# A change to a kernel

A Trainium2 kernel in raw Bass. Each change is traced through the code before it is run; then its result is given, and at the end why.

## The inputs

From the reference program:

~~~python
kernel_name = 'mk_seq_postln_d1_jaxref_r4_5ff36b'
~~~

The reference program's inputs, by name, type and shape:

~~~text
L0_attn_x: float32 [8, 512, 256]
L0_attn_W_disp: float32 [256, 256]
L0_attn_W_val: float32 [256, 256]
L0_attn_rel_pos_emb: float32 [64, 16]
L0_attn_strain_fused_w: float32 [32, 16]
L0_attn_strain_fused_b: float32 [32]
L0_attn_pos_proj_w: float32 [16, 16]
L0_attn_bond_out_w: float32 [1, 16]
L0_attn_damage_out_w: float32 [1, 16]
L0_attn_damage_out_b: float32 [1]
L0_attn_c_proj_w: float32 [256, 256]
L0_ffn_W1: float32 [1024, 256]
L0_ffn_b1: float32 [1024]
L0_ffn_W2: float32 [256, 1024]
L0_ffn_b2: float32 [256]
~~~

## The kernel

This version passes the check below. Parts that the changes do not touch are left out, as marked.

~~~python
import concourse.bass as bass
from concourse import mybir
from concourse.alu_op_type import AluOpType as ALU
from contextlib import ExitStack
ACT = mybir.ActivationFunctionType
AX_X = mybir.AxisListType.X
F32 = mybir.dt.float32
P = 128
B, T, C = 8, 512, 256
NH, HS, BD = 16, 16, 16
W = 64
FF = 4 * C
EPS = 1e-5
HPG = P // (2 * BD)
HG = NH // HPG
CC = C // P
TB = T // P
KB = T // W
MS = W // 4
SLOTS = 8
BAND = 2 * W
VW = HS + 1
FC = FF // P
HALF = 2 * P
LEAD = 6
TANH, COMBINE, MASK, MAXIMUM, EXP = 5, 7, 9, 10, 15
VALUES = 9
BANDS, STRIDE = 21, 6
TURN_O = (31, 37, 43, 47)
PROJECT = (32, 38, 44, 48)
TURN0, TURN1 = 45, 59
HIDDEN = (46, 49, 50, 51, 61, 62, 63, 64)
FEED = (53, 54, 66, 68)
NEXT_G = (55, 56, 57, 57)
G_ORDER = (2, 3, 0, 1)
HIDDEN_BANK = (1, 0, 1, 0, 0, 1, 0, 1)
FEED_BANK = (1, 0, 0, 1)
MAGIC = 1.5 * 2.0 ** 23
MASKED = -1e30
POOL_SLOTS = frozenset(w for w in range(W) if w % 4 != 3)
def on_pool(w):
    return sum(1 for v in range(w) if v in POOL_SLOTS)
NP_ = on_pool(W)
def first_token(w):
    return W - 4 - 4 * (w // 4)
def post_ln_block(nc, xT, x_rows, w_disp, w_valT, relT, strain_wT, strain_b, pos_wT, bond_w, damage_w,
                  damage_b, c_projT, w1T, b1, w2T, b2, out):
    scratch = nc.dram_tensor("band_scratch", (KB, W, NH * BAND), F32, kind="Internal").ap()
    with ExitStack() as ctx:
        def sb(name, *shape):
            return ctx.enter_context(nc.sbuf_tensor(name, list(shape), F32))
        def sem(name):
            return ctx.enter_context(nc.semaphore(name))
        ring = sb("ring", P, SLOTS, HG, T)
        G = sb("G", P, HG, W + T)
# ... lines 56 to 58 left out
        L = sb("L", P, TB * HG, 2, W, HPG)
        E_ = sb("E_", P, TB, NH, W)
# ... lines 61 to 65 left out
        xt = sb("xt", P, TB, C)
        x1T = sb("x1T", P, CC, HALF)
        hT = sb("hT", P, FC, HALF)
        mx = sb("mx", P, TB * NH)
# ... lines 70 to 95 left out
        def ps(name):
            return ctx.enter_context(nc.psum_tensor(name, [P, 512], F32))
        lg_ps = [ps("lg_ps0"), ps("lg_ps1")]
        lt_ps = ps("lt_ps")
        G_ps = ctx.enter_context(nc.psum_tensor("G_ps", [P, 2, T], F32))
# ... lines 101 to 108 left out
        xg_in, xv_in, xt_in = sem("xg_in"), sem("xv_in"), sem("xt_in")
        g_full, g_evac = sem("g_full"), sem("g_evac")
# ... lines 111 to 114 left out
        tanh_done, logit_done, masked = sem("tanh_done"), sem("logit_done"), sem("masked")
        max_done, sub_done, exp_done = sem("max_done"), sem("sub_done"), sem("exp_done")
        skew_out = [sem(f"skew_out{i}") for i in range(TB)]
# ... lines 118 to 122 left out
        cp_full, sum_done, stat_done = sem("cp_full"), sem("sum_done"), sem("stat_done")
        aggr_done, ve_done, rstd_done = sem("aggr_done"), sem("ve_done"), sem("rstd_done")
        norm_done = sem("norm_done")
        xt_full, xt_evac, b2_added = sem("xt_full"), sem("xt_evac"), sem("b2_added")
        h_full, h_gelu = sem("h_full"), sem("h_gelu")
        f2_full = sem("f2_full")
        stored = sem("stored")
        def wait(eng, s, n):
            if not isinstance(n, int) or n > 0:
                eng.wait_ge(s, n)
        def batches(eng, body):
            body(0, main=True, post=False, late=False, ahead=True)
            body(1, main=True, post=True, late=False, ahead=True)
            with eng.Fori(2, B - 1) as j:
                body(j, main=True, post=True, late=True, ahead=True)
            body(B - 1, main=True, post=True, late=True, ahead=False)
            body(B, main=False, post=True, late=True, ahead=False)
            body(B + 1, main=False, post=False, late=True, ahead=False)
        def due(j, step, at, post, late):
            if post and step == at:
                return j - 1
            if late and step == at - W:
                return j - 2
            return None
        block = ctx.enter_context(nc.Block())
        @block.sync
        def _(sp):
            def load(dst, src, s):
                sp.dma_start(dst, src).then_inc(s, 16)
            load(wd, w_disp.rearrange("(g p) c -> p g c", p=64), loads_a)
            load(xg[:], xT[0].rearrange("(c p) t -> p c t", p=P), xg_in)
            load(rel, relT, loads_a)
            sp.wait_ge(zeros_done, 1)
            for h in range(HPG):
                load(bdiag[16 * h:16 * h + 16, 32 * h:32 * h + 32], strain_wT, loads_a)
# ... lines 158 to 170 left out
            load(w2[:], w2T.rearrange("(c p) n -> p c n", p=P), loads_c)
            sp.wait_ge(zeros_done, 2)
            ez = E_[:, :, :, :].rearrange("p a b c -> p (a b c)")
            zdst = scratch.rearrange("k r n -> (k r) n").rearrange("(a p) n -> p a n", p=P)
            for a in range(2):
                sp.dma_start(zdst[:, 2 * a:2 * a + 2, :], ez.rearrange("p (a n) -> p a n", a=2)).then_inc(scratch_zero, 16)
            def body(j, main, post, late, ahead):
                if ahead:
                    wait(sp, g_full, 4 * j + 4)
                    load(xg[:], xT[bass.ds(j + 1, 1)].rearrange("a (c p) t -> p (a c) t", p=P), xg_in)
                if not (post or late):
                    sp.wait_ge(scratch_zero, 32)
                if post:
                    wait(sp, v_full, 4 * j - 4)
                    load(xv[:, :, W:W + T], xT[bass.ds(j - 1, 1)].rearrange("a (c p) t -> p (a c) t", p=P), xv_in)
                if late:
                    wait(sp, norm_done, 8 * j - 8)
                    load(out[bass.ds(j - 2, 1)].rearrange("a (n p) c -> p (a n) c", p=P), xt[:], stored)
                if post:
                    wait(sp, stored, 16 * j - 16)
                    load(xt[:], x_rows[bass.ds(j - 1, 1)].rearrange("a (n p) c -> p (a n) c", p=P), xt_in)
                    sp.wait_ge(scratch_zero, 32)
                    wait(sp, pv_done, 16 * j - 16)
                    for tb in range(TB):
                        wait(sp, exp_done, 4 * j - 4 + tb + 1)
                        for half in range(2):
                            src = E_[64 * half:64 * half + 64, tb, :, :]
                            dst = bass.AP(tensor=scratch.tensor, offset=(2 * tb + half) * W * NH * BAND + 1,
                                          ap=[[NH * BAND + 1, W], [BAND, NH], [1, W]])
                            sp.dma_start(dst, src).then_inc(skew_out[tb], 16)
                    for n in range(TB * HG):
                        tb, hg = n // HG, n % HG
                        if hg == 0:
                            sp.wait_ge(scratch_zero, 32)
                            wait(sp, skew_out[tb], 32 * j)
                        wait(sp, pt_full, 16 * j - 16 + max(n - 3, 0))
                        src = scratch[2 * tb:2 * tb + 2, :, hg * HPG * BAND:(hg + 1) * HPG * BAND]
                        load(band[:, n % 4, :, :].rearrange("p h n -> p (h n)"),
                             src.rearrange("k r n -> (k r) n"), band_in[n % 4])
            batches(sp, body)
            sp.wait_ge(stored, 16 * B)
        @block.scalar
        def _(act):
            act.wait_ge(loads_b, 80)
            nc.scalar.mul(dbias[:, 1:2], dbias[:, 0:1], 0.5).then_inc(prep_done, 1)
            act.wait_ge(loads_c, 32)
            nc.scalar.activation(wtmp, w1[:].rearrange("p a b -> p (a b)"), ACT.Abs,
                                 accum_out=tern[:, 0:1]).then_inc(tern_sum, 1)
            act.wait_ge(tern_sum, 1)
            nc.scalar.activation(wtmp, w2[:].rearrange("p a b -> p (a b)"), ACT.Abs,
                                 accum_out=tern[:, 1:2]).then_inc(tern_sum, 1)
            def gelu(j, w):
                v = ring[:, w % SLOTS, :, first_token(w):T]
                wait(act, diff_pool, NP_ * j + on_pool(w + 1))
                wait(act, diff_dve, W * j + w + 1)
                nc.scalar.activation(v, v, ACT.Gelu, bias=posb[:, w:w + 1]).then_inc(gelu_done, 1)
            def logits_out(j, m):
                wait(act, slot_used, W * j + 4 * m + 4)
                wait(act, lt_full, 16 * j + m - 1)
                nc.scalar.copy(lg_sb[:, m % 2, :], lg_ps[m % 2][:]).then_inc(lg_evac, 1)
            def hidden_gelu(j, n):
                wait(act, h_full, 8 * j + n + 1)
                if n == 4:
                    wait(act, f2_full, 4 * j + 2)
                if n == 0:
                    wait(act, f2_full, 4 * j)
                for i in range(2):
                    f = 2 * (n % 4) + i
                    ins = nc.scalar.activation(hT[:, f, :], ms_ps[HIDDEN_BANK[n]][:, i * HALF:(i + 1) * HALF],
                                               ACT.Gelu, bias=b1_sb[:, f:f + 1])
                ins.then_inc(h_gelu, 1)
            def body(j, main, post, late, ahead):
                for step in range(W):
                    if main:
                        gelu(j, step)
                    if post and step == 0:
                        logits_out(j - 1, MS - 1)
                    if main and step % 4 == 0 and step:
                        logits_out(j, step // 4 - 1)
                    if post and step == TANH:
                        wait(act, lt_evac, 16 * j)
                        nc.scalar.activation(L[:, :, 1, :, :], L[:, :, 1, :, :], ACT.Tanh,
                                             bias=dbias[:, 1:2], scale=0.5).then_inc(tanh_done, 1)
                    if post and step == EXP:
                        wait(act, sub_done, 1 * j)
                        for tb in range(TB):
                            e = E_[:, tb, :, :].rearrange("p b c -> p (b c)")
                            nc.scalar.activation(e, e, ACT.Exp).then_inc(exp_done, 1)
                    for n in range(8):
                        if (b := due(j, step, HIDDEN[n] + 1, post, late)) is not None:
                            hidden_gelu(b, n)
            act.wait_ge(prep_done, 5)
            act.wait_ge(pos_made, 2)
            batches(act, body)
        def strain_operands(w, hg):
            k, lo = W - 1 - w, first_token(w)
            now = G[:, hg:hg + 2, W + lo:W + T] if hg else G_ps[:, :, lo:T]
            return ring[:, w % SLOTS, hg:hg + 2, lo:T], G[:, hg:hg + 2, W + lo - k:W + T - k], now
        @block.gpsimd
        def _(pool):
            nc.gpsimd.memset(ones[:], 1.0).then_inc(tern_step, 1)
            pool.wait_ge(tern_step, 1)
            nc.gpsimd.affine_select(out=ident[:], in_=ones[:], pattern=[[-1, P]], compare_op=ALU.is_equal, fill=0.0,
                                    base=0, channel_multiplier=1).then_inc(prep_done, 1)
            nc.gpsimd.memset(mask[:], 0.0).then_inc(tern_step, 1)
            pool.wait_ge(tern_step, 2)
            nc.gpsimd.affine_select(out=mask[:], in_=mask[:], pattern=[[1, W]], compare_op=ALU.is_ge, fill=MASKED,
                                    base=1 - W, channel_multiplier=1).then_inc(prep_done, 1)
            nc.gpsimd.memset(minus_half[:], -0.5).then_inc(prep_done, 1)
            nc.gpsimd.memset(V1[:, :, :, HS:VW], 1.0).then_inc(prep_done, 1)
            pool.wait_ge(prep_done, 5)
            def strain(j, w):
                if w in POOL_SLOTS:
                    wait(pool, g_evac, 4 * j + 4)
                    wait(pool, slot_used, 64 * j + w - SLOTS + 1)
                    out_w, past, now = strain_operands(w, 2)
                    nc.gpsimd.tensor_tensor(out_w, past, now, ALU.subtract).then_inc(diff_pool, 1)
            def rstd_of(j, n):
                wait(pool, ve_done, 8 * j + n + 1)
                nc.gpsimd.tensor_tensor(rstd[:, n:n + 1], ve[:, n:n + 1], minus_half[:], ALU.pow).then_inc(rstd_done, 1)
            def add_b2(j, half):
                wait(pool, xt_full, 2 * j + half + 1)
                for n in range(2):
                    ins = nc.gpsimd.tensor_tensor(xt[:, 2 * half + n, :], xt[:, 2 * half + n, :], b2_sb[:], ALU.add)
                ins.then_inc(b2_added, 1)
            def body(j, main, post, late, ahead):
                for step in range(W):
                    if main and step < W - LEAD:
                        strain(j, step + LEAD)
                    if ahead and step >= W - LEAD:
                        strain(j + 1, step + LEAD - W)
                    if post and step == MASK:
                        wait(pool, logit_done, 1 * j)
                        nc.gpsimd.tensor_tensor(E_[:, 0, :, :], E_[:, 0, :, :],
                                                mask[:].unsqueeze(1).to_broadcast([P, NH, W]),
                                                ALU.add).then_inc(masked, 1)
                    for tb in range(TB):
                        if post and step == PROJECT[tb] + 1:
                            rstd_of(j - 1, tb)
                    for half, turn in ((0, TURN0), (1, TURN1)):
                        if (b := due(j, step, turn + 1, post, late)) is not None:
                            add_b2(b, half)
                    for n in range(TB):
                        if (b := due(j, step, FEED[n] + 2, post, late)) is not None:
                            rstd_of(b, TB + n)
            pool.wait_ge(pos_made, 2)
            for w in range(LEAD):
                strain(0, w)
            batches(pool, body)
        @block.vector
        def _(dve):
            for z in (ring[0:64, 1, 0, 0:P], ring[0:16, 1, 1, 0:P], wlog[:]):
                ins = nc.vector.memset(z, 0.0)
            ins.then_inc(zeros_done, 1)
            nc.vector.memset(E_[:], 0.0).then_inc(zeros_done, 1)
            for z in (G[:, :, 0:W], xv[:, :, 0:W], lg_ps[0][:], lg_ps[1][:]):
                ins = nc.vector.memset(z, 0.0)
# ... lines 328 to 332 left out
            dve.wait_ge(pos_made, 1)
            nc.vector.tensor_scalar(posb[:], lt_ps[:, 0:W], sbias[:, 0:1], None, ALU.add).then_inc(pos_made, 1)
            def ternary():
                def step(ins):
                    steps[0] += 1
                    ins.then_inc(tern_step, 1)
                    dve.wait_ge(tern_step, steps[0])
                steps = [2]
                dve.wait_ge(tern_tot, 1)
                step(nc.vector.tensor_scalar(tern[:, 2:4], o_ps[:, 0:2], 1.0 / (FF * C), 1e-8, ALU.mult, ALU.max))
                step(nc.vector.reciprocal(tern[:, 4:6], tern[:, 2:4]))
                for n, wt in enumerate((w1, w2)):
                    v = wt[:].rearrange("p a b -> p (a b)")
                    r = wtmp
                    step(nc.vector.tensor_scalar(r, v, tern[:, 4 + n:5 + n], MAGIC, ALU.mult, ALU.add))
                    step(nc.vector.tensor_scalar(r, r, MAGIC, 1.0, ALU.subtract, ALU.min))
                    step(nc.vector.scalar_tensor_tensor(out=r, in0=r, scalar=-1.0, in1=v, op0=ALU.max, op1=ALU.subtract))
                    step(nc.vector.tensor_tensor(v, v, r, ALU.add))
                nc.vector.tensor_copy(tern[:, 6:7], tern[:, 4:5]).then_inc(tern_done, 1)
            def g_copy(j):
                for n, hg in enumerate(G_ORDER):
                    wait(dve, g_full, 4 * j + n + 1)
                    if n == 0:
                        wait(dve, diff_pool, NP_ * j)
                        wait(dve, diff_dve, W * j)
                    nc.vector.tensor_copy(G[:, hg, W:W + T], g_ps[hg]).then_inc(g_evac, 1)
                wait(dve, g_evac, 4 * j + 4)
            def strain(j, w):
                wait(dve, slot_used, 64 * j + w - SLOTS + 1)
                for hg in (0,) if w in POOL_SLOTS else (0, 2):
                    out_w, past, now = strain_operands(w, hg)
                    ins = nc.vector.tensor_tensor(out_w, past, now, ALU.subtract)
                ins.then_inc(diff_dve, 1)
            def logits_turned(j, m):
                wait(dve, lt_full, 16 * j + m + 1)
                if m == 0:
                    wait(dve, logit_done, 1 * j)
                nc.vector.tensor_copy(L[:, :, :, 4 * m:4 * m + 4, :].rearrange("p g y w h -> p g y (w h)"),
                                      lt_ps[:].rearrange("p (g y r) -> p g y r", g=TB * HG, y=2)).then_inc(lt_evac, 1)
            e_rows = E_[:].rearrange("p a b c -> p (a b) c")
            def combine(j):
                wait(dve, tanh_done, 1 * j)
                for tb in range(TB):
                    wait(dve, skew_out[tb], 32 * j - 32)
                for h in range(HPG):
                    ins = nc.vector.scalar_tensor_tensor(
                        out=E_[:].rearrange("p a (g h) w -> p (a g) h w", h=HPG)[:, :, h, :], in0=L[:, :, 1, :, h],
                        scalar=-5.0, in1=L[:, :, 0, :, h], op0=ALU.mult, op1=ALU.add)
                ins.then_inc(logit_done, 1)
            def maximum(j):
                wait(dve, masked, 1 * j)
                nc.vector.tensor_reduce(mx[:], e_rows, AX_X, ALU.max).then_inc(max_done, 1)
            def less_maximum(j):
                wait(dve, max_done, 1 * j)
                nc.vector.tensor_tensor(e_rows, e_rows, mx[:].unsqueeze(2).to_broadcast([P, TB * NH, W]),
                                        ALU.subtract).then_inc(sub_done, 1)
            def values_out(j, n):
                wait(dve, v_full, 4 * j + n + 1)
                nc.vector.tensor_copy(V1[:, 2 * n:2 * n + 2, :, 0:HS].rearrange("p k h d -> p (k h) d"),
                                      ms_ps[n % 2][:].rearrange("p (k d) -> p k d", d=HS)).then_inc(v_evac, 1)
            def band_turned(j, n):
                wait(dve, pt_full, 16 * j + n + 1)
                wait(dve, pv_done, 16 * j + max(n - 1, 0))
                nc.vector.tensor_copy(pt_sb[:, n % 2, :, :].rearrange("p h t -> p (h t)"),
                                      ms_ps[n % 2][:]).then_inc(pt_evac, 1)
            def attention_out(j, tb):
                o = o_ps[:, 0:NH * VW].rearrange("p (h d) -> p h d", d=VW)
                wait(dve, pv_done, 16 * j + 4 * tb + 4)
                nc.vector.reciprocal(rden[:, tb % 2, :], o[:, :, HS]).then_inc(den_done, 1)
                wait(dve, den_done, 4 * j + tb + 1)
                wait(dve, ot_full, 4 * j + max(tb - 1, 0))
                nc.vector.tensor_tensor(o_sb[:, tb % 2, :].rearrange("p (h d) -> p h d", d=HS), o[:, :, 0:HS],
                                        rden[:, tb % 2, :].unsqueeze(2).to_broadcast([P, NH, HS]),
                                        ALU.mult).then_inc(o_norm, 1)
            def attention_turned(j, tb):
                wait(dve, ot_full, 4 * j + tb + 1)
                wait(dve, cp_full, 4 * j + max(tb - 1, 0))
                nc.vector.tensor_copy(oT_sb[:, tb % 2, :, :].rearrange("p c t -> p (c t)"),
                                      ms_ps[0][:, 0:CC * P]).then_inc(ot_evac, 1)
            def sum_and_stats(j, n, arrived, value):
                row = xt[:, n % TB, :]
                product = ms_ps[1 if n < TB else FEED_BANK[n - TB]][:, 0:C]
                wait(dve, arrived, value)
                nc.vector.tensor_tensor(row, product, row, ALU.add).then_inc(sum_done, 1)
                wait(dve, sum_done, 8 * j + n + 1)
                nc.vector.bn_stats(stats[:, n, :], row).then_inc(stat_done, 1)
                dve.wait_ge(zeros_done, 3)
                wait(dve, stat_done, 8 * j + n + 1)
                nc.vector.bn_aggr(mv[:, n, :], stats[:, n, :]).then_inc(aggr_done, 1)
                wait(dve, aggr_done, 8 * j + n + 1)
                nc.vector.tensor_scalar(ve[:, n:n + 1], mv[:, n, 1:2], EPS, None, ALU.add).then_inc(ve_done, 1)
            def normalise(j, n):
                wait(dve, rstd_done, 8 * j + n + 1)
                nc.vector.tensor_scalar(xt[:, n % TB, :], xt[:, n % TB, :], mv[:, n, 0:1], rstd[:, n:n + 1],
                                        ALU.subtract, ALU.mult).then_inc(norm_done, 1)
            def tokens_turned(j, half):
                wait(dve, xt_full, 2 * j + half + 1)
                if half:
                    wait(dve, h_full, 8 * j + 4)
                else:
                    wait(dve, h_full, 8 * j)
                nc.vector.tensor_copy(x1T[:].rearrange("p c (n t) -> p n c t", n=2),
                                      ms_ps[half][:].rearrange("p (n c t) -> p n c t", n=2, c=CC)).then_inc(xt_evac, 1)
            def body(j, main, post, late, ahead):
                for step in range(W):
                    m = step // 4
                    if ahead and step == W - LEAD:
                        g_copy(j + 1)
                    if post and step == COMBINE:
                        combine(j)
                    if post and step == 3:
                        logits_turned(j - 1, MS - 1)
                    if main and step % 4 == 3 and m:
                        logits_turned(j, m - 1)
                    for n in range(4):
                        if post and step == VALUES + 2 + 2 * n:
                            values_out(j - 1, n)
                    for tb in range(TB):
                        at = step - BANDS - STRIDE * tb
                        if post and 1 <= at < 5:
                            band_turned(j - 1, 4 * tb + at - 1)
                        if post and at == 6:
                            attention_out(j - 1, tb)
                        if post and step == TURN_O[tb] + 1:
                            attention_turned(j - 1, tb)
                    for half, turn in ((0, TURN0), (1, TURN1)):
                        if (b := due(j, step, turn + 1, post, late)) is not None:
                            tokens_turned(b, half)
                    if main and step < W - LEAD:
                        strain(j, step + LEAD)
                    if ahead and step >= W - LEAD:
                        strain(j + 1, step + LEAD - W)
                    if post and step == MAXIMUM:
                        maximum(j)
                    if post and step == MAXIMUM + 2:
                        less_maximum(j)
                    for tb in range(TB):
                        if post and step == PROJECT[tb] + 1:
                            wait(dve, xt_in, 16 * j)
                            sum_and_stats(j - 1, tb, cp_full, 4 * j - 4 + tb + 1)
                        if post and step == PROJECT[tb] + 3:
                            normalise(j - 1, tb)
                    for n in range(TB):
                        feed = FEED[n]
                        if (b := due(j, step, feed + 1, post, late)) is not None:
                            wait(dve, b2_added, 2 * b + n // 2 + 1)
                            sum_and_stats(b, TB + n, f2_full, 4 * b + n + 1)
                        if (b := due(j, step, feed + 4, post, late)) is not None:
                            normalise(b, TB + n)
                    if not (post or late) and step == 24:
                        ternary()
                        dve.wait_ge(scratch_zero, 32)
            g_copy(0)
            for w in range(LEAD):
# ... lines 487 to 489 left out
        def _(pe):
            pe.wait_ge(loads_a, 16 * (2 + 5 * HPG))
            pe.wait_ge(zeros_done, 3)
            for c in range(CC):
# ... lines 494 to 500 left out
            def project_g(j, hg):
                if hg == G_ORDER[0]:
                    wait(pe, xg_in, 16 * j + 16)
                if hg < 2:
                    wait(pe, diff_dve, W * j)
                else:
                    wait(pe, g_evac, 4 * j)
                    wait(pe, sum_done, 8 * j - 16 + 5 + (hg - 2))
                for c in range(CC):
                    ins = nc.tensor.matmul(g_ps[hg], Wc[:, c, hg, :], xg[:, c, :], start=(c == 0), stop=(c == CC - 1))
                ins.then_inc(g_full, 1)
            def slot_logits(j, w):
                wait(pe, gelu_done, W * j + w + 1)
                m, s = w // 4, w % 4
                if s == 0:
                    wait(pe, lg_evac, 16 * j + m - 1)
                lo = first_token(w)
                for hg in range(HG):
                    ins = nc.tensor.matmul(lg_ps[m % 2][32 * hg:32 * hg + 32, lo:T], wlog[:, s, :],
                                           ring[:, w % SLOTS, hg, lo:T], start=(s == 0), stop=(s == 3))
                ins.then_inc(slot_used, 1)
            def turn_logits(j, m):
                wait(pe, lg_evac, 16 * j + m + 1)
                wait(pe, lt_evac, 16 * j + m)
                for tb in range(TB):
                    ins = nc.tensor.transpose(lt_ps[:, tb * P:(tb + 1) * P], lg_sb[:, m % 2, tb * P:(tb + 1) * P], ident[:])
                ins.then_inc(lt_full, 1)
            def values(j, n):
                if n == 0:
                    wait(pe, xv_in, 16 * j + 16)
                if n < 2:
                    wait(pe, sum_done, 8 * j - 1 + n)
                else:
                    wait(pe, v_evac, 4 * j + n - 1)
                for i in range(2):
                    kb = 2 * n + i
                    for c in range(CC):
                        ins = nc.tensor.matmul(ms_ps[n % 2][:, i * C:(i + 1) * C], xv[:, c, W * kb:W * kb + P],
                                               wv[:, c, :], start=(c == 0), stop=(c == CC - 1))
                ins.then_inc(v_full, 1)
            def turn_band(j, n):
# ... lines 542 to 547 left out
                elif hg == 1 and tb >= 2:
                    wait(pe, sum_done, 8 * j + tb - 1)
                else:
                    wait(pe, pt_evac, 16 * j + n - 1)
# ... lines 552 to 568 left out
            def turn_attention(j, tb):
                wait(pe, o_norm, 4 * j + tb + 1)
                if tb < TB - 1:
                    wait(pe, pt_evac, 16 * j + 4 * tb + 7)
                else:
                    wait(pe, xt_evac, 2 * j + 1)
                for c in range(CC):
                    ins = nc.tensor.transpose(ms_ps[0][:, c * P:(c + 1) * P], o_sb[:, tb % 2, c * P:(c + 1) * P], ident[:])
                ins.then_inc(ot_full, 1)
            def project_attention(j, tb):
                wait(pe, ot_evac, 4 * j + tb + 1)
                if tb < TB - 1:
                    wait(pe, pt_evac, 16 * j + 4 * tb + 8)
                else:
                    wait(pe, h_gelu, 8 * j + 1)
                for c in range(CC):
                    ins = nc.tensor.matmul(ms_ps[1][:, 0:C], oT_sb[:, tb % 2, c, :], cp[:, c, :],
                                           start=(c == 0), stop=(c == CC - 1))
                ins.then_inc(cp_full, 1)
            def turn_tokens(j, half, ahead=False):
                wait(pe, norm_done, 8 * j + (6 if half else 2))
                if half == 0:
                    wait(pe, ot_evac, 4 * j + 3)
                else:
                    wait(pe, sum_done, 8 * j + 5)
                    if ahead:
                        wait(pe, g_evac, 4 * j + 12)
                for n in range(2):
                    for c in range(CC):
                        ins = nc.tensor.transpose(ms_ps[half][:, (n * CC + c) * P:(n * CC + c + 1) * P],
                                                  xt[:, 2 * half + n, c * P:(c + 1) * P], ident[:])
                ins.then_inc(xt_full, 1)
            def hidden(j, n, ahead=False):
                if n % 4 == 0:
                    wait(pe, xt_evac, 2 * j + n // 4 + 1)
                if n == 0:
                    wait(pe, sum_done, 8 * j + 3)
                elif n == 1:
                    wait(pe, ot_evac, 4 * j + 4)
                elif n == 2:
                    wait(pe, sum_done, 8 * j + 4)
                elif n == 4:
                    wait(pe, sum_done, 8 * j + 6)
                    if ahead:
                        wait(pe, g_evac, 4 * j + 12)
                elif n != 5:
                    wait(pe, h_gelu, 8 * j + n - 1)
                for i in range(2):
                    f = 2 * (n % 4) + i
                    for c in range(CC):
                        ins = nc.tensor.matmul(ms_ps[HIDDEN_BANK[n]][:, i * HALF:(i + 1) * HALF],
                                               w1[:, c, f * P:(f + 1) * P], x1T[:, c, :],
                                               start=(c == 0), stop=(c == CC - 1))
                ins.then_inc(h_full, 1)
            def feed_out(j, n):
                wait(pe, h_gelu, 8 * j + 4 * (n // 2) + 4)
                for f in range(FC):
                    ins = nc.tensor.matmul(ms_ps[FEED_BANK[n]][:, 0:C], hT[:, f, (n % 2) * P:(n % 2 + 1) * P], w2[:, f, :],
                                           start=(f == 0), stop=(f == FC - 1))
                ins.then_inc(f2_full, 1)
            def body(j, main, post, late, ahead):
                for step in range(W):
                    for tb in range(TB):
                        at = step - BANDS - STRIDE * tb
                        if post and 0 <= at < 4:
                            turn_band(j - 1, 4 * tb + at)
                    if main:
                        slot_logits(j, step)
                    if post and step == 1:
                        turn_logits(j - 1, MS - 1)
                    if main and step % 4 == 1 and step > 4:
                        turn_logits(j, step // 4 - 1)
                    for n in range(4):
                        if post and step == VALUES + 2 * n:
                            values(j - 1, n)
                    for tb in range(TB):
                        at = step - BANDS - STRIDE * tb
                        if post and 2 <= at < 6:
                            weigh_values(j - 1, 4 * tb + at - 2)
                        if post and step == TURN_O[tb]:
                            turn_attention(j - 1, tb)
                        if post and step == PROJECT[tb]:
                            project_attention(j - 1, tb)
                    if post and step == TURN0:
                        turn_tokens(j - 1, 0)
                    for n in range(8):
                        if (b := due(j, step, HIDDEN[n], post, late)) is not None:
                            hidden(b, n, ahead)
                    for n in range(4):
                        if (b := due(j, step, FEED[n], post, late)) is not None:
                            feed_out(b, n)
                        if ahead and step == NEXT_G[n]:
                            project_g(j + 1, G_ORDER[n])
                    if post and step == TURN1:
                        turn_tokens(j - 1, 1, ahead)
                    if not (post or late) and step == 52:
                        pe.wait_ge(tern_done, 1)
                    if not (post or late) and step == 12:
                        pe.wait_ge(g_evac, HG)
                        pe.wait_ge(tern_sum, 2)
                        nc.tensor.matmul(o_ps[:, 0:2], ones[:], tern[:, 0:2], start=True, stop=True).then_inc(tern_tot, 1)
            for hg in G_ORDER:
                project_g(0, hg)
            pe.wait_ge(prep_done, 5)
            pe.wait_ge(loads_b, 80)
            batches(pe, body)
def kernel(**inputs):
# ... lines 676 to 679 left out
    def t(name):
        return np.ascontiguousarray(np.asarray(inputs[name]).T)
# ... lines 682 to 701 left out
    args = [nc.dram_tensor(f"in_{n}", a.shape, mybir.dt.from_np(a.dtype), kind="ExternalInput").ap()
            for n, a in data.items()]
    result = nc.dram_tensor("out_0", (B, T, C), F32, kind="ExternalOutput").ap()
# ... lines 705 to 708 left out
~~~

## The check

Each version is built for the chip and then run in the instruction-level simulator with its race detector on. The run must end, and the outputs must be finite and agree with the reference within bounds. A version can fail by a data race, a semaphore race, a deadlock, NaN or inf, wrong values, a read of memory that it has not written, or a refusal by the build. The simulator fills memory that was never written with NaN and refuses most reads of bytes that still belong to an earlier tile.

## Change 1, to the kernel above

~~~diff
--- before.py
+++ after.py
@@ -22,19 +22,24 @@
 VW = HS + 1
 FC = FF // P
 HALF = 2 * P
+GELU_LEAD = 2
 LEAD = 6
-TANH, COMBINE, MASK, MAXIMUM, EXP = 5, 7, 9, 10, 15
-VALUES = 9
-BANDS, STRIDE = 21, 6
-TURN_O = (31, 37, 43, 47)
-PROJECT = (32, 38, 44, 48)
-TURN0, TURN1 = 45, 59
-HIDDEN = (46, 49, 50, 51, 61, 62, 63, 64)
-FEED = (53, 54, 66, 68)
+TANH, MASK, EXP = 4, 9, 16
+COMBINE = (6, 7, 8, 8)
+MAXIMUM = (10, 11, 12, 13)
+LESS = (11, 12, 13, 14)
+VALUES = (12, 14, 16, 18)
+BANDS, STRIDE = 22, 6
+TURN_O = (32, 38, 44, 48)
+PROJECT = (33, 39, 45, 49)
+TURN = (46, 63)
+HIDDEN = (47, 50, 51, 53, 65, 66, 67, 69)
+FEED = (59, 61, 70, 72)
 NEXT_G = (55, 56, 57, 57)
 G_ORDER = (2, 3, 0, 1)
 HIDDEN_BANK = (1, 0, 1, 0, 0, 1, 0, 1)
 FEED_BANK = (1, 0, 0, 1)
+HIDDEN_LAG = 1
 MAGIC = 1.5 * 2.0 ** 23
 MASKED = -1e30
 POOL_SLOTS = frozenset(w for w in range(W) if w % 4 != 3)
@@ -187,8 +192,6 @@
                     wait(sp, norm_done, 8 * j - 8)
                     load(out[bass.ds(j - 2, 1)].rearrange("a (n p) c -> p (a n) c", p=P), xt[:], stored)
                 if post:
-                    wait(sp, stored, 16 * j - 16)
-                    load(xt[:], x_rows[bass.ds(j - 1, 1)].rearrange("a (n p) c -> p (a n) c", p=P), xt_in)
                     sp.wait_ge(scratch_zero, 32)
                     wait(sp, pv_done, 16 * j - 16)
                     for tb in range(TB):
@@ -198,6 +201,8 @@
                             dst = bass.AP(tensor=scratch.tensor, offset=(2 * tb + half) * W * NH * BAND + 1,
                                           ap=[[NH * BAND + 1, W], [BAND, NH], [1, W]])
                             sp.dma_start(dst, src).then_inc(skew_out[tb], 16)
+                    wait(sp, stored, 16 * j - 16)
+                    load(xt[:], x_rows[bass.ds(j - 1, 1)].rearrange("a (n p) c -> p (a n) c", p=P), xt_in)
                     for n in range(TB * HG):
                         tb, hg = n // HG, n % HG
                         if hg == 0:
@@ -241,8 +246,10 @@
                 ins.then_inc(h_gelu, 1)
             def body(j, main, post, late, ahead):
                 for step in range(W):
-                    if main:
-                        gelu(j, step)
+                    if main and step < W - GELU_LEAD:
+                        gelu(j, step + GELU_LEAD)
+                    if ahead and step >= W - GELU_LEAD:
+                        gelu(j + 1, step + GELU_LEAD - W)
                     if post and step == 0:
                         logits_out(j - 1, MS - 1)
                     if main and step % 4 == 0 and step:
@@ -252,15 +259,17 @@
                         nc.scalar.activation(L[:, :, 1, :, :], L[:, :, 1, :, :], ACT.Tanh,
                                              bias=dbias[:, 1:2], scale=0.5).then_inc(tanh_done, 1)
                     if post and step == EXP:
-                        wait(act, sub_done, 1 * j)
                         for tb in range(TB):
+                            wait(act, sub_done, TB * j - TB + tb + 1)
                             e = E_[:, tb, :, :].rearrange("p b c -> p (b c)")
                             nc.scalar.activation(e, e, ACT.Exp).then_inc(exp_done, 1)
                     for n in range(8):
-                        if (b := due(j, step, HIDDEN[n] + 1, post, late)) is not None:
+                        if (b := due(j, step, HIDDEN[n] + HIDDEN_LAG, post, late)) is not None:
                             hidden_gelu(b, n)
             act.wait_ge(prep_done, 5)
             act.wait_ge(pos_made, 2)
+            for w in range(GELU_LEAD):
+                gelu(0, w)
             batches(act, body)
         def strain_operands(w, hg):
             k, lo = W - 1 - w, first_token(w)
@@ -300,18 +309,18 @@
                     if ahead and step >= W - LEAD:
                         strain(j + 1, step + LEAD - W)
                     if post and step == MASK:
-                        wait(pool, logit_done, 1 * j)
+                        wait(pool, logit_done, HPG * j)
                         nc.gpsimd.tensor_tensor(E_[:, 0, :, :], E_[:, 0, :, :],
                                                 mask[:].unsqueeze(1).to_broadcast([P, NH, W]),
                                                 ALU.add).then_inc(masked, 1)
                     for tb in range(TB):
                         if post and step == PROJECT[tb] + 1:
                             rstd_of(j - 1, tb)
-                    for half, turn in ((0, TURN0), (1, TURN1)):
-                        if (b := due(j, step, turn + 1, post, late)) is not None:
+                    for half in range(2):
+                        if (b := due(j, step, TURN[half] + 1, post, late)) is not None:
                             add_b2(b, half)
                     for n in range(TB):
-                        if (b := due(j, step, FEED[n] + 2, post, late)) is not None:
+                        if (b := due(j, step, FEED[n] + 3, post, late)) is not None:
                             rstd_of(b, TB + n)
             pool.wait_ge(pos_made, 2)
             for w in range(LEAD):
@@ -366,25 +375,24 @@
             def logits_turned(j, m):
                 wait(dve, lt_full, 16 * j + m + 1)
                 if m == 0:
-                    wait(dve, logit_done, 1 * j)
+                    wait(dve, logit_done, HPG * j)
                 nc.vector.tensor_copy(L[:, :, :, 4 * m:4 * m + 4, :].rearrange("p g y w h -> p g y (w h)"),
                                       lt_ps[:].rearrange("p (g y r) -> p g y r", g=TB * HG, y=2)).then_inc(lt_evac, 1)
-            e_rows = E_[:].rearrange("p a b c -> p (a b) c")
-            def combine(j):
-                wait(dve, tanh_done, 1 * j)
-                for tb in range(TB):
-                    wait(dve, skew_out[tb], 32 * j - 32)
-                for h in range(HPG):
-                    ins = nc.vector.scalar_tensor_tensor(
-                        out=E_[:].rearrange("p a (g h) w -> p (a g) h w", h=HPG)[:, :, h, :], in0=L[:, :, 1, :, h],
-                        scalar=-5.0, in1=L[:, :, 0, :, h], op0=ALU.mult, op1=ALU.add)
-                ins.then_inc(logit_done, 1)
-            def maximum(j):
-                wait(dve, masked, 1 * j)
-                nc.vector.tensor_reduce(mx[:], e_rows, AX_X, ALU.max).then_inc(max_done, 1)
-            def less_maximum(j):
-                wait(dve, max_done, 1 * j)
-                nc.vector.tensor_tensor(e_rows, e_rows, mx[:].unsqueeze(2).to_broadcast([P, TB * NH, W]),
+            def combine(j, h):
+                if h == 0:
+                    wait(dve, tanh_done, 1 * j)
+                    for tb in range(TB):
+                        wait(dve, skew_out[tb], 32 * j - 32)
+                nc.vector.scalar_tensor_tensor(
+                    out=E_[:].rearrange("p a (g h) w -> p (a g) h w", h=HPG)[:, :, h, :], in0=L[:, :, 1, :, h],
+                    scalar=-5.0, in1=L[:, :, 0, :, h], op0=ALU.mult, op1=ALU.add).then_inc(logit_done, 1)
+            def maximum(j, tb):
+                wait(dve, masked if tb == 0 else logit_done, 1 * j if tb == 0 else HPG * j)
+                nc.vector.tensor_reduce(mx[:, tb * NH:(tb + 1) * NH], E_[:, tb, :, :], AX_X, ALU.max).then_inc(max_done, 1)
+            def less_maximum(j, tb):
+                wait(dve, max_done, TB * j - TB + tb + 1)
+                nc.vector.tensor_tensor(E_[:, tb, :, :], E_[:, tb, :, :],
+                                        mx[:, tb * NH:(tb + 1) * NH].unsqueeze(2).to_broadcast([P, NH, W]),
                                         ALU.subtract).then_inc(sub_done, 1)
             def values_out(j, n):
                 wait(dve, v_full, 4 * j + n + 1)
@@ -438,14 +446,17 @@
                     m = step // 4
                     if ahead and step == W - LEAD:
                         g_copy(j + 1)
-                    if post and step == COMBINE:
-                        combine(j)
+                    for h in range(HPG):
+                        if post and step == COMBINE[h]:
+                            combine(j, h)
                     if post and step == 3:
                         logits_turned(j - 1, MS - 1)
-                    if main and step % 4 == 3 and m:
+                    if main and step == 8:
+                        logits_turned(j, 0)
+                    if main and step % 4 == 3 and m > 1:
                         logits_turned(j, m - 1)
                     for n in range(4):
-                        if post and step == VALUES + 2 + 2 * n:
+                        if post and step == VALUES[n] + 1:
                             values_out(j - 1, n)
                     for tb in range(TB):
                         at = step - BANDS - STRIDE * tb
@@ -455,17 +466,18 @@
                             attention_out(j - 1, tb)
                         if post and step == TURN_O[tb] + 1:
                             attention_turned(j - 1, tb)
-                    for half, turn in ((0, TURN0), (1, TURN1)):
-                        if (b := due(j, step, turn + 1, post, late)) is not None:
+                    for half in range(2):
+                        if (b := due(j, step, TURN[half] + 1, post, late)) is not None:
                             tokens_turned(b, half)
                     if main and step < W - LEAD:
                         strain(j, step + LEAD)
                     if ahead and step >= W - LEAD:
                         strain(j + 1, step + LEAD - W)
-                    if post and step == MAXIMUM:
-                        maximum(j)
-                    if post and step == MAXIMUM + 2:
-                        less_maximum(j)
+                    for tb in range(TB):
+                        if post and step == MAXIMUM[tb]:
+                            maximum(j, tb)
+                        if post and step == LESS[tb]:
+                            less_maximum(j, tb)
                     for tb in range(TB):
                         if post and step == PROJECT[tb] + 1:
                             wait(dve, xt_in, 16 * j)
@@ -474,10 +486,10 @@
                             normalise(j - 1, tb)
                     for n in range(TB):
                         feed = FEED[n]
-                        if (b := due(j, step, feed + 1, post, late)) is not None:
+                        if (b := due(j, step, feed + 2, post, late)) is not None:
                             wait(dve, b2_added, 2 * b + n // 2 + 1)
                             sum_and_stats(b, TB + n, f2_full, 4 * b + n + 1)
-                        if (b := due(j, step, feed + 4, post, late)) is not None:
+                        if (b := due(j, step, feed + 5, post, late)) is not None:
                             normalise(b, TB + n)
                     if not (post or late) and step == 24:
                         ternary()
@@ -505,7 +517,7 @@
                     wait(pe, diff_dve, W * j)
                 else:
                     wait(pe, g_evac, 4 * j)
-                    wait(pe, sum_done, 8 * j - 16 + 5 + (hg - 2))
+                    wait(pe, h_gelu, 8 * j - 16 + 3 + (hg - 2))
                 for c in range(CC):
                     ins = nc.tensor.matmul(g_ps[hg], Wc[:, c, hg, :], xg[:, c, :], start=(c == 0), stop=(c == CC - 1))
                 ins.then_inc(g_full, 1)
@@ -585,20 +597,18 @@
                     ins = nc.tensor.matmul(ms_ps[1][:, 0:C], oT_sb[:, tb % 2, c, :], cp[:, c, :],
                                            start=(c == 0), stop=(c == CC - 1))
                 ins.then_inc(cp_full, 1)
-            def turn_tokens(j, half, ahead=False):
+            def turn_tokens(j, half):
                 wait(pe, norm_done, 8 * j + (6 if half else 2))
                 if half == 0:
                     wait(pe, ot_evac, 4 * j + 3)
                 else:
                     wait(pe, sum_done, 8 * j + 5)
-                    if ahead:
-                        wait(pe, g_evac, 4 * j + 12)
                 for n in range(2):
                     for c in range(CC):
                         ins = nc.tensor.transpose(ms_ps[half][:, (n * CC + c) * P:(n * CC + c + 1) * P],
                                                   xt[:, 2 * half + n, c * P:(c + 1) * P], ident[:])
                 ins.then_inc(xt_full, 1)
-            def hidden(j, n, ahead=False):
+            def hidden(j, n):
                 if n % 4 == 0:
                     wait(pe, xt_evac, 2 * j + n // 4 + 1)
                 if n == 0:
@@ -609,8 +619,6 @@
                     wait(pe, sum_done, 8 * j + 4)
                 elif n == 4:
                     wait(pe, sum_done, 8 * j + 6)
-                    if ahead:
-                        wait(pe, g_evac, 4 * j + 12)
                 elif n != 5:
                     wait(pe, h_gelu, 8 * j + n - 1)
                 for i in range(2):
@@ -620,12 +628,16 @@
                                                w1[:, c, f * P:(f + 1) * P], x1T[:, c, :],
                                                start=(c == 0), stop=(c == CC - 1))
                 ins.then_inc(h_full, 1)
-            def feed_out(j, n):
-                wait(pe, h_gelu, 8 * j + 4 * (n // 2) + 4)
-                for f in range(FC):
+            def feed_out(j, n, part, ahead):
+                if part == 0:
+                    wait(pe, h_gelu, 8 * j + 4 * (n // 2) + 4)
+                if part == 0 and n < 2 and ahead:
+                    wait(pe, g_evac, 4 * j + 9 + n)
+                for f in range(part * FC // 2, (part + 1) * FC // 2):
                     ins = nc.tensor.matmul(ms_ps[FEED_BANK[n]][:, 0:C], hT[:, f, (n % 2) * P:(n % 2 + 1) * P], w2[:, f, :],
                                            start=(f == 0), stop=(f == FC - 1))
-                ins.then_inc(f2_full, 1)
+                if part:
+                    ins.then_inc(f2_full, 1)
             def body(j, main, post, late, ahead):
                 for step in range(W):
                     for tb in range(TB):
@@ -639,7 +651,7 @@
                     if main and step % 4 == 1 and step > 4:
                         turn_logits(j, step // 4 - 1)
                     for n in range(4):
-                        if post and step == VALUES + 2 * n:
+                        if post and step == VALUES[n]:
                             values(j - 1, n)
                     for tb in range(TB):
                         at = step - BANDS - STRIDE * tb
@@ -649,18 +661,18 @@
                             turn_attention(j - 1, tb)
                         if post and step == PROJECT[tb]:
                             project_attention(j - 1, tb)
-                    if post and step == TURN0:
-                        turn_tokens(j - 1, 0)
+                    for half in range(2):
+                        if (b := due(j, step, TURN[half], post, late)) is not None:
+                            turn_tokens(b, half)
                     for n in range(8):
                         if (b := due(j, step, HIDDEN[n], post, late)) is not None:
-                            hidden(b, n, ahead)
+                            hidden(b, n)
                     for n in range(4):
-                        if (b := due(j, step, FEED[n], post, late)) is not None:
-                            feed_out(b, n)
+                        for part in range(2):
+                            if (b := due(j, step, FEED[n] + part, post, late)) is not None:
+                                feed_out(b, n, part, ahead)
                         if ahead and step == NEXT_G[n]:
                             project_g(j + 1, G_ORDER[n])
-                    if post and step == TURN1:
-                        turn_tokens(j - 1, 1, ahead)
                     if not (post or late) and step == 52:
                         pe.wait_ge(tern_done, 1)
                     if not (post or late) and step == 12:
~~~

### Trace

1. The diff, in order.
   - Constants: GELU_LEAD=2. COMBINE, MAXIMUM, LESS and VALUES become per-part step tables. TANH becomes 4, EXP 16 and BANDS 22. TURN=(46,63), HIDDEN=(47,50,51,53,65,66,67,69), FEED=(59,61,70,72), HIDDEN_LAG=1.
   - sync: the `xt` load (`stored`, `xt_in`) moves behind the skew writes.
   - scalar: gelu runs two slots ahead over `ring`. Exp waits on `sub_done` per tb.
   - gpsimd: the mask wait becomes HPG*j, add_b2 follows TURN+1, and the late rstd follows FEED+3.
   - vector: combine is split by h, maximum and less_maximum by tb (`mx`, `E_`). logits_turned(j,0) moves to step 8, and the late sums and normalises move to FEED+2 and FEED+5.
   - tensor: project_g waits on `h_gelu` instead of `sum_done`. turn_tokens and hidden lose their g_evac waits. feed_out is split into two parts with new g_evac waits. turn_tokens goes through due().

2. Softmax counts, j=1. HPG=128/32=4. combine(1,0..3) at steps 6, 7, 8, 8 brings `logit_done` to 4. The mask wait `HPG * j` is 4. maximum(tb=0) waits for `masked`, and the other three wait for logit_done 4. less_maximum(tb) waits for `max_done, TB*j-TB+tb+1` = tb+1. Exp(tb) waits for sub_done tb+1 and touches only `E_[:, tb]`. Each wait covers every write to its block. This closes on those counts.

3. Does moving logits_turned(j,0) to step 8 overwrite `L` under combine? The combine loop comes earlier in the same step, and `wait(dve, logit_done, HPG * j)` covers all four instructions. PE makes lt_full 16j+1 at step 5, and turn_logits(j,1) at step 9 waits for lt_evac 16j+1. Tanh at step 4 waits for lt_evac 16j, made at DVE step 3. Closed.

4. Gelu lead. At ACT step s, gelu(s+2) waits for the strain of slot s+2, which DVE and Pool issue at step s-4. At step 62, gelu(j+1,0) needs strain(j+1,0), issued at step 58. Bodies with ahead=False issue nothing past slot 63, and body 0 is preceded by gelu(0,0) and gelu(0,1). logits_out(j,m) at step 4m+4 needs slot_logits 4m+3, whose gelu was issued before it. Closed.

5. Moved `xt` load. It needs stored 16j-16 and stays on the same queue. exp_done comes from ACT step 16, while the first reader, sum_and_stats at step 34, waits for xt_in 16j. Closed.

6. Banks shared with project_g. The `g_ps` list is in a left-out line, but the old waits (sum 5 for hg 2, sum 6 for hg 3, FEED_BANK 1 then 0) suggest hg 2 uses bank 1 and hg 3 bank 0. The new waits, h_gelu 8b+3 and 8b+4 with b=j-1, cover hidden n=2 (bank 1) and n=3 (bank 0). The feeds then wait for g_evac 4b+9 (bank 1) and 4b+10 (bank 0). In body 1 project_g(2,2) waits for h_gelu 3, made at ACT step 52; PE reaches that wait at step 55. Feed 0 at step 59 waits for g_evac 9, made by g_copy(2) at DVE step 58. Under that mapping this closes.

7. Split feed_out. Part 0 covers f 0..3 with start at f=0, and part 1 covers f 4..7 with stop at f=7 and the single f2_full. Feed 0 runs at steps 59 and 60, feed 1 at 61 and 62. They use separate banks, and the matmuls issued between them target `lg_ps`. f2_full 4b+1 and 4b+2 are produced by PE step 62. Closed.

8. First half of the tokens, body 1. turn_tokens(0,0) at step 46 waits for norm_done 2. DVE normalises n=0 and n=1 at steps 36 and 42. Closed.

9. Second half, body 1, b=0. PE issues turn_tokens(0,1) at step 63 with the unchanged line `wait(pe, norm_done, 8 * j + (6 if half else 2))`, so it needs norm_done >= 6. Who makes the fifth and sixth increments? n=0..3 come at PROJECT+3 = 36, 42, 48, 52, which gives 4. n=4 is due at FEED[0]+5 = 64, and n=5 at FEED[1]+5 = 66. In due(), `post and step == at` cannot be true for 64 or 66, so the branch `late and step == at - W` takes them: body 2, steps 0 and 2. Before the change they were at steps 57 and 58, ahead of TURN1=59.

10. Can DVE reach body 2, step 2, past its normalise, while PE stands at body 1, step 63? PE has issued slot_logits(1,63) in that same step, before the turn, so slot_used reaches 128.
    - Body 1, step 63: logits_turned(1,14) needs lt_full 31, made at PE step 61. strain(2,5) needs slot_used 128+5-7 = 126. sum_and_stats(0,5) needs f2_full 2, present after PE step 62; its b2_added 1 comes from Pool step 47. All are available.
    - Body 2, step 0: strain(2,6) needs 127. normalise(0,4) needs rstd_done 5, from Pool step 62. norm_done becomes 5.
    - Body 2, step 1: strain(2,7) needs 128. Available.
    - Body 2, step 2: strain(2,8) comes before the normalise lines in the DVE body. `wait(dve, slot_used, 64 * j + w - SLOTS + 1)` asks for 128+8-8+1 = 129.

11. Who makes slot_used 129? Only `ins.then_inc(slot_used, 1)` in slot_logits(2,0), at PE body 2, step 0. PE issues that after turn_tokens(0,1), which waits for norm_done 6. The sixth increment is normalise(0,5), behind strain(2,8) on DVE. PE waits for DVE and DVE waits for PE. The Trainium skill's queue account gives no escape: DVE is strict FIFO, and TensorE pulls only LDWEIGHTS ahead while its matmuls stay in program order.

12. Could another norm_done increment fill the count? Batch 1's normalises start in body 2 at step 36, behind the same blocked strain. Batch 0 is the first batch, so nothing is left over from earlier ones. norm_done stays at 5. Neither the strain wait nor the norm wait is conditional on data.

13. Remaining places. hidden(b,4..7) at 65 and later, and the late feeds at 70..73, lie behind the blocked turn. turn_band and weigh_values are partly left out and are not judged. They precede step 63 and raise neither norm_done nor slot_used in any printed line. No unordered access was found in bodies 0 and 1.

14. Weighing. The cycle of steps 9 to 11 is certain on every schedule, at the end of body 1, and no earlier fault shows in the printed lines. A race hidden in the denser bank schedule is only possible. The forecast is a hang: PE at norm_done >= 6, DVE at slot_used >= 129, the other engines draining behind them.

Verdict before the run: it deadlocks (chance of passing: 3 in 100).

### Result

The version deadlocked.

~~~text
DeadlockException: Deadlock detected!
simulate(): machine quiescent with 7 timeline(s) still parked — deadlock:
  Core 0: DVE waits for PE, PE waits for DVE.
  The program has branches, so an instruction said to be still to come may never run.
  Core 0: DVE is stuck at I-8235 (FusedRegOps, just before kernel.py:442): xt_full (Sem154) is 1 and must be >= 2. PE I-5825 (Matmult, kernel.py:608) would add 1, but comes 4 instructions after I-5821, where PE is stuck; 6 more instructions would add to it.
  Core 0: PE is stuck at I-5821 (EventSemaphore, just before kernel.py:608): norm_done (Sem153) is 4 and must be >= 6. DVE I-3280 (TensorScalarPtr, kernel.py:434) would add 1, but comes 5 instructions after I-8235, where DVE is stuck; 27 more instructions would add to it.
  Core 0: SP is stuck at I-8213 (FusedRegOps, just before kernel.py:156): norm_done (Sem153) is 4 and must be >= 8. DVE I-3280 (TensorScalarPtr, kernel.py:434) would add 1, but comes 5 instructions after I-8235, where DVE is stuck; 27 more instructions would add to it.
  Core 0: ACT is stuck at I-8220 (FusedRegOps, just before kernel.py:244): h_full (Sem157) is 4 and must be >= 5. PE I-5881 (Matmult, kernel.py:627) would add 1, but comes 29 instructions after I-5821, where PE is stuck; 27 more instructions would add to it.
  Core 0: PL is stuck at I-2175 (TensorTensor, kernel.py:303): xt_full (Sem154) is 1 and must be >= 2. PE I-5825 (Matmult, kernel.py:608) would add 1, but comes 4 instructions after I-5821, where PE is stuck; 6 more instructions would add to it.
~~~

## Trying a fix

Step 9 found the fault: PE's `norm_done` wait for 6 precedes the moved normalises. DVE stops sooner than steps 10–12 say: `tokens_turned(0, 1)`, wanting `xt_full` 2, precedes `normalise(0, 4)`, so `norm_done` stays 4. Rows 2 and 3 need only four normalises; the wait over-asks.

~~~diff
--- before.py
+++ after.py
@@ -599,5 +599,5 @@
                 ins.then_inc(cp_full, 1)
             def turn_tokens(j, half):
-                wait(pe, norm_done, 8 * j + (6 if half else 2))
+                wait(pe, norm_done, 8 * j + (4 if half else 2))
                 if half == 0:
                     wait(pe, ot_evac, 4 * j + 3)
~~~

Count 4 covers the normalises of `xt` rows 2 and 3, and `sum_done` 8j+5 still protects bank 1. PE then releases `tokens_turned` and `add_b2`, and hidden 4 gets sum 6 from DVE step 63. Normalises 5 and 6 touch rows 0 and 1 and increment after the counted ones, as half 0 already allows. The remaining risk is a bank race in left-out lines that the deadlock hid; passing is likely. Chance of passing: 84 in 100.

The patched version passed the check.

The run confirms that asking for four lets the version run to its end; it was not run on a chip. The patch cures the fault: the transpose still waits for the normalises that write rows 2 and 3, and `sum_done` stays in place. No part of the change and no overlap is given up. The pass reports no bank race, but does not show the left-out `g_ps` mapping.

## Why change 1 failed

The deciding rule comes from the code and the Trainium skill's TensorE page: VectorE's queue is strict FIFO and matmuls keep program order, so neither engine passes its wait. Before the change, `feed + 4` put the two extra normalises at steps 57 and 58, ahead of `TURN1` = 59, so the needlessly high count was harmless. By that rule a chip would hang too (not run).

The trace in hindsight. Step 9 decided it: the wait for 6 with only four increments before step 63.

Step 10 is false where it says "norm_done becomes 5". `tokens_turned(0, 1)`, due at 64, comes first in body 2, step 0, so `normalise(0, 4)` is not reached.

Steps 10 and 11 close the cycle through `strain(2,8)` and 129. DVE does not get that far; the cycle runs through `xt_full`.

Step 12, "norm_done stays at 5", should read 4, and batch 1's normalises stand behind the blocked `tokens_turned(0, 1)`, not "behind the same blocked strain". Step 14, "DVE at slot_used >= 129", has the same error.

Step 6 rested on an inferred bank mapping of `g_ps`. The pass of the patched version is consistent with it but does not prove it, and the left-out parts of `turn_band` and `weigh_values` remain unread.

Step 7 is not exact where it says that the matmuls between the feeds target `lg_ps`: at PE step 61 the transposes of `turn_logits(1, 14)` write `lt_ps`. That is neither feed's bank, so its conclusion is unaffected.

To carry over. When steps of a software pipeline are moved, check for every cumulative wait that each increment it needs can happen without anything that stands behind that wait. Then walk the partner engine's body in line order, since a wait earlier in the same step can block the needed increment.
